# A change to a kernel

A Trainium2 kernel in raw Bass. Each change is traced through the code before it is run; then its result is given, and at the end why.

## The inputs

From the reference program:

~~~python
kernel_name = 'mk_seq_preln_d1_jaxref_r8_38cda3'
_drawn_inputs = setup_inputs
def setup_inputs(seed: int=0):
    np.random.seed(seed)
    _w = jnp.asarray
    def _L0_attn_setup():
        import jax, jax.numpy as jnp
        import numpy as np
        HEADS, D_MODEL, D_V = (16, 128, 64)
        D_K = D_MODEL // HEADS
        key = jax.random.key(seed)
        k1, k2, k3, k4, k5 = jax.random.split(key, 5)
        B, T = (2, 256)
        s = 1.0 / np.sqrt(D_MODEL)
        return {'x': jax.random.normal(k1, (B, T, D_MODEL), dtype=jnp.float32), 'Wq': jax.random.normal(k2, (D_MODEL, HEADS * D_K), dtype=jnp.float32) * s, 'Wk': jax.random.normal(k3, (D_MODEL, HEADS * D_K), dtype=jnp.float32) * s, 'Wv': jax.random.normal(k4, (D_MODEL, HEADS * D_V), dtype=jnp.float32) * s, 'Wo': jax.random.normal(k5, (HEADS * D_V, D_MODEL), dtype=jnp.float32) * (1.0 / np.sqrt(HEADS * D_V))}
    _L0_attn_in = _L0_attn_setup()
    def _L0_ffn_setup():
        import jax, jax.numpy as jnp
        import numpy as np
        NUM_EXPERTS = 8
        EXPERT_CAPACITY = 2.0
        key = jax.random.key(seed)
        k1, k2, k3, k4 = jax.random.split(key, 4)
        B, T, C, H, E = (4, 512, 128, 512, NUM_EXPERTS)
        x = jax.random.normal(k1, (B, T, C), jnp.float32)
        gate_w = jax.random.normal(k2, (C, E), jnp.float32) * 0.02
        w1 = jax.random.normal(k3, (E, C, H), jnp.float32) * 0.02
        w2 = jax.random.normal(k4, (E, H, C), jnp.float32) * 0.02
        return {'x': x, 'gate_w': gate_w, 'w1': w1, 'w2': w2}
    _L0_ffn_in = _L0_ffn_setup()
    _d = {'L0_attn_x': _L0_attn_in['x'], 'L0_attn_Wq': _L0_attn_in['Wq'], 'L0_attn_Wk': _L0_attn_in['Wk'], 'L0_attn_Wv': _L0_attn_in['Wv'], 'L0_attn_Wo': _L0_attn_in['Wo'], 'L0_ffn_gate_w': _L0_ffn_in['gate_w'], 'L0_ffn_w1': _L0_ffn_in['w1'], 'L0_ffn_w2': _L0_ffn_in['w2']}
    _x0 = _d['L0_attn_x']
    _d['L0_attn_x'] = jax.random.normal(jax.random.fold_in(jax.random.key(seed), 1), (16, 256, 128), dtype=_x0.dtype)
    del _x0
    return _d
def setup_inputs(seed=0):
    import zlib
    import numpy as np
    out = dict(_drawn_inputs(seed))
    spreads = {}
    factors = {'L0_ffn_gate_w': 5.358, 'L0_ffn_w1': 4.79, 'L0_ffn_w2': 4.711}
    for name, (base, spread) in spreads.items():
        noise = np.random.default_rng([zlib.crc32(name.encode()), seed]).standard_normal(out[name].shape)
        drawn = base * np.exp(spread * noise) if base else spread * noise
        out[name] = jnp.asarray(drawn.astype(out[name].dtype))
    for name, factor in factors.items():
        out[name] = (out[name] * factor).astype(out[name].dtype)
    return out
~~~

## The kernel

This version passes the check below. Parts that the changes do not touch are left out, as marked.

~~~python
import numpy as np
import concourse.bass as bass
from concourse import mybir
from contextlib import ExitStack
F32 = mybir.dt.float32
F32R = mybir.dt.float32r
BF16 = mybir.dt.bfloat16
U32 = mybir.dt.uint32
ALU = mybir.AluOpType
ACT = mybir.ActivationFunctionType
AX = mybir.AxisListType
P = 128
B, T, D = 16, 256, 128
TB = T // P
H, DK, DV = 16, 8, 64
HG = 4
G = H // HG
ROWS = P // HG
HALF = P // 2
UNITS = B * G
E, FF = 8, 512
CAP = 2 * T // E
# ... lines 23 to 25 left out
RING = 2
# ... lines 27 to 41 left out
def has(index, n):
    return not isinstance(index, int) or 0 <= index < n
def await_count(engine, sem, count):
    if not isinstance(count, int) or count > 0:
        engine.wait_ge(sem, count)
def bcast(ap, axis, n):
    ap = ap.unsqueeze(axis)
    shape = list(ap.shape)
    shape[axis] = n
    return ap.broadcast_to(shape)
def f32(ap):
    return ap.bitcast(F32)
def block_kernel(nc, x, w_q, w_k, w_v, w_o, gate_w, w1, w2, out):
    x_tiles = x.rearrange("b (t p) d -> p (b t) d", p=P)
    out_tiles = out.rearrange("b (t p) d -> p (b t) d", p=P)
    with ExitStack() as ctx:
# ... lines 58 to 61 left out
        def sem(name):
            return ctx.enter_context(nc.semaphore(name))
# ... lines 64 to 89 left out
        is_low = sb("is_low", [P, 2])
        hi_sign = sb("hi_sign", [P, 2])
# ... lines 92 to 105 left out
        with ExitStack() as early:
# ... lines 107 to 109 left out
            k_diag = [k_diag_even, sa("k_diag_odd", [P, G, HG, T], F32R)]
            qT = [sa(f"qT{r}", [P, G, T], F32R) for r in range(RING)]
# ... lines 112 to 114 left out
            v_odd = sa("v_odd", [P, TB, H * DV])
            v_sb = [sa("v_even", [P, TB, H * DV]), v_odd]
            wv_hi = sa("wv_hi", [P, H * DV], F32R)
            wv_lo = sa("wv_lo", [P, H * DV], F32R)
            qk_hi = sa("qk_hi", [P, 2, T], F32R)
            qk_lo = sa("qk_lo", [P, 2, T], F32R)
# ... lines 121 to 129 left out
            wo_sb = sa("wo_sb", [P, H * DV // P, D])
            wv_raw = sa("wv_raw", [P, H * DV])
            xT_hi = [sa(f"xT_hi{r}", [P, T], F32R) for r in range(RING)]
            xT_lo = [sa(f"xT_lo{r}", [P, T], F32R) for r in range(RING)]
            wqk_raw = sa("wqk_raw", [P, 2, H * DK])
            wqk_hi = sa("wqk_hi", [P, 2, H * DK], F32R)
            wqk_lo = sa("wqk_lo", [P, 2, H * DK], F32R)
# ... lines 137 to 149 left out
        q_rows = [nc.dram_tensor(f"q_rows{r}", [H, DK, 4, T], F32).ap() for r in range(RING)]
        k_rows = [nc.dram_tensor(f"k_rows{r}", [H, DK, 4, T], F32).ap() for r in range(RING)]
        tok_rows = nc.dram_tensor("tok_rows", [P, CAP], BF16).ap()
        s0_ps = ps("s0_ps", [P, HG, P])
        s1_ps = ps("s1_ps", [P, HG, T])
        t_ps = [ps(f"t_ps{r}", [P, 512]) for r in range(RING)]
        ctx_ps = ps("ctx_ps", [P, 2, T])
        misc_ps = [ps(f"misc_ps{r}", [P, 512]) for r in range(RING)]
        pick_ps = [misc_ps[0][:, :].rearrange("p (e s) -> p e s", e=E),
                   s0_ps[:, :, :].rearrange("p i (a s) -> p (i a) s", a=2)]
        h_ps = [s1_ps[:, 2 * r:2 * r + 2, :] for r in range(RING)]
        y_ps = t_ps[1][:, :].rearrange("p (q d) -> p q d", q=QB)
        side_ps = t_ps[0]
        out_ps = ctx_ps[:, :, :].rearrange("p t (a d) -> p t a d", a=2)
        last_halves = [to[:, 0:T].rearrange("p (a d) -> p a d", a=2) for to in (misc_ps[1], s1_ps[:, 0, :])]
        last_out_ps = [to.rearrange("p (t a d) -> p t a d", t=TB, a=2)
                       for to in (misc_ps[0][:, :], s0_ps[:, :, :].rearrange("p i q -> p (i q)"),
                                  t_ps[0][:, :], misc_ps[1][:, :])]
        last_place = [half for part in (xin_hi[0], xin_lo[0]) for half in
                      (part[:, 0:EP, :, :].rearrange("p e q s -> p e (q s)"),
# ... lines 170 to 176 stand in the diff
            return out_ps if b < LAST else last_out_ps[b - LAST]
        def place_of(b):
            return place[b % RING][:, :, :] if b < LAST else last_place[b - LAST]
        XPARTS = (0, 1, 4, 8, 12, 16)
        x_loaded = [sem(f"x_loaded{i}") for i in range(len(XPARTS) - 1)]
        wqk_loaded = sem("wqk_loaded")
        wv_loaded = sem("wv_loaded")
        wo_loaded = sem("wo_loaded")
        consts = sem("consts")
        consts2 = sem("consts2")
        zeroed = [sem(f"zeroed{r}") for r in range(RING)]
        halves = sem("halves")
# ... lines 189 to 192 left out
        stats1 = sem("stats1")
        var1_done = sem("var1_done")
        rstd1_done = sem("rstd1_done")
        xn1_ready = sem("xn1_ready")
        xT_done = sem("xT_done")
        xT_hi_done = sem("xT_hi_done")
        xT_ready = sem("xT_ready")
        qk_done = sem("qk_done")
        qk_hi_done = sem("qk_hi_done")
        qk_lo_done = sem("qk_lo_done")
        qk_stored = sem("qk_stored")
        zeroed_own = sem("zeroed_own")
# ... lines 205 to 211 stand in the diff
        v_done = sem("v_done")
        v_ready = sem("v_ready")
        s0_done = sem("s0_done")
        s1_done = sem("s1_done")
        max0 = sem("max0")
        max1 = sem("max1")
        exp0 = sem("exp0")
        exp1 = sem("exp1")
        filled0 = sem("filled0")
        inv0 = sem("inv0")
        inv1 = sem("inv1")
        normed = sem("normed")
# ... lines 224 to 268 left out
        y_lo_ready = sem("y_lo_ready")
        last_y_hi = sem("last_y_hi")
        last_y_ready = sem("last_y_ready")
        last_half_done = sem("last_half_done")
        last_half_added = sem("last_half_added")
        last_half_ready = sem("last_half_ready")
        place_ready = sem("place_ready")
        out_done = sem("out_done")
        out_hi_added = sem("out_hi_added")
        out_ready = sem("out_ready")
        stored = sem("stored")
        QK_STORES = 16 * 4
# ... lines 281 to 290 stand in the diff
            with engine.Fori(2, STATIC // 2) as pair:
                for k in range(2):
                    batch(pair * 2 + k, k)
            for b in range(STATIC, B):
                batch(b, b % 2)
        def at(u, units):
            return isinstance(u, int) and u in units
        block = ctx.enter_context(nc.Block())
        @block.sync
        def _(sp):
            def load_x(i):
                part = slice(XPARTS[i] * TB, XPARTS[i + 1] * TB)
                sp.dma_start(x_all[:, part, :], x_tiles[:, part, :]).then_inc(x_loaded[i], 16)
            def load_rows(b, groups, loaded, heads=range(HG)):
                sp.dma_start(f32(qT[b % RING][:, groups, :]),
                             q_rows[b % RING].rearrange("(j i) d r t -> (i d r) j t", j=G)[:, groups, :]).then_inc(loaded, 16)
                for i in heads:
                    sp.dma_start(f32(k_diag[b % RING][i * ROWS:(i + 1) * ROWS, groups, i, :]),
                                 k_rows[b % RING].rearrange("(j i) d r t -> i (d r) j t", j=G)[i][:, groups, :]).then_inc(loaded, 16)
            w2_parts = w2.rearrange("e (k p) c -> p e k c", p=P)
            load_x(0)
            sp.dma_start(wv_raw[:, :], w_v).then_inc(wv_loaded, 16)
            load_x(1)
            sp.dma_start(wo_sb[:, :, :], w_o.rearrange("(c p) n -> p c n", p=P)).then_inc(wo_loaded, 16)
            sp.dma_start(gate_sb[:, :], gate_w).then_inc(wo_loaded, 16)
            for b in range(B):
                sp.wait_ge(qk_hi_done, b + 1)
# ... lines 318 to 336 stand in the diff
                    load_rows(b, slice(1, G), qk_loaded)
                else:
                    load_rows(b, slice(0, G), qk_loaded)
                if b == 1:
                    for i in range(2, len(XPARTS) - 1):
                        load_x(i)
                if b == 4:
                    sp.dma_start(w1_raw[:, :, :], w1.rearrange("e c h -> c e h")).then_inc(w1_loaded, 16)
                if b == 6:
                    sp.dma_start(w2_first[:, :, :, :], w2_parts[:, 0:EP, :, :]).then_inc(w2_loaded, 16)
            rows = tok_rows.rearrange("(b e) s -> b (e s)", e=E)
            def store_toks(p):
                part = slice(p * HALF, (p + 1) * HALF)
                sp.wait_ge(row_ready[p], 1)
                sp.dma_start(tok_rows[part, :], tok_row[:, :]).then_inc(row_stored, 16)
                sp.wait_ge(row_stored, 16 * (p + 1))
            def load_toks(i):
                await_count(sp, pick_ready, (i - 1) * LB)
                if i < RING:
                    sp.wait_ge(qk_done, B)
                    sp.wait_ge(xT_done, B)
                    sp.wait_ge(wv_lo_done, 1)
                sp.dma_start(toks[i % RING][:, :, :],
                             bcast(rows[i * LB:(i + 1) * LB, :], 0, P)).then_inc(toks_loaded[i], 16)
# ... lines 361 to 363 left out
            sp.wait_ge(ctx_done, UNITS - G)
            sp.dma_start(w2_rest[:, :, :, :], w2_parts[:, EP:E, :, :]).then_inc(w2_loaded, 16)
# ... lines 366 to 370 left out
            with sp.Fori(0, LAST) as b:
                sp.wait_ge(out_ready, b + 1)
                sp.dma_start(out_tiles[:, bass.ds(b * TB, TB), :], x_all[:, bass.ds(b * TB, TB), :]).then_inc(stored, 16)
            for b in range(LAST, B - 1, 2):
                sp.wait_ge(out_ready, b + 1)
                sp.dma_start(out_tiles[:, b * TB:(b + 1) * TB, :], x_all[:, b * TB:(b + 1) * TB, :]).then_inc(stored, 16)
            sp.wait_ge(last_half_ready, 2)
            sp.dma_start(out_tiles[:, B * TB - 1:, :], x_all[:, B * TB - 1:, :]).then_inc(stored, 16)
            sp.wait_ge(stored, 16 * (B + 1))
        @block.gpsimd
        def _(pool):
# ... lines 382 to 404 left out
            def half_products():
                lower, upper = slice(0, HALF), slice(HALF, P)
                for rows, a in ((lower, 0), (upper, 1)):
                    nc.gpsimd.tensor_copy(half_masks[rows, 0, :], causal_halves[rows, a, :])
                    nc.gpsimd.tensor_copy(half_masks[rows, 1, :], causal_halves[rows, a, :])
# ... lines 410 to 422 left out
            def norm1_scale(b):
                pool.wait_ge(stats1, b + 1)
                nc.gpsimd.tensor_tensor(var1[:, :], mv1[:, :, 1], eps_sb[:, :], ALU.add).then_inc(var1_done, 1)
                pool.wait_ge(var1_done, b + 1)
                nc.gpsimd.tensor_tensor(rstd1[:, :], var1[:, :], neg_half[:, :], ALU.pow).then_inc(rstd1_done, 1)
            def norm_scale(b):
                pool.wait_ge(stats2, b + 1)
                nc.gpsimd.tensor_tensor(var2[:, :], mv2[:, :, 1], eps_sb[:, :], ALU.add).then_inc(var2_done, 1)
# ... lines 431 to 436 left out
            def batch(b, par):
                for j in range(G):
# ... lines 439 to 443 left out
                    if has(u, UNITS):
                        pool.wait_ge(inv0, u + 1)
                        await_count(pool, t_done, (u - 1) * 3)
                        nc.gpsimd.tensor_tensor(
                            probn[r][:, 0:HG * P].rearrange("p (i k) -> p i k", i=HG),
                            prob[r][:, 0:HG * P].rearrange("p (i k) -> p i k", i=HG),
                            bcast(inv[:, r, 0, :], 2, P), ALU.mult).then_inc(normed, 1)
                    if has(u, UNITS):
                        pool.wait_ge(inv1, u + 1)
                        nc.gpsimd.tensor_tensor(
                            probn[r][:, HG * P:].rearrange("p (i k) -> p i k", i=HG),
                            prob[r][:, HG * P:].rearrange("p (i k) -> p i k", i=HG),
                            bcast(inv[:, r, 1, :], 2, T), ALU.mult).then_inc(normed, 1)
            mask_shapes()
            norm1_scale(0)
            pool.wait_ge(rstd1_done, 1)
# ... lines 460 to 465 stand in the diff
                                        eps_sb[:, 0:1].broadcast_to([P, HG * T]), 0.0, None, ALU.mult).then_inc(zeroed[1], 1)
            nc.gpsimd.iota(tok_no[:, :], pattern=[[P, TB]], base=0, channel_multiplier=1,
                           allow_small_or_imprecise_dtypes=True).then_inc(numbered, 1)
            nc.gpsimd.iota(col_no[:, :], pattern=[[1, T]], base=0, channel_multiplier=0,
                           allow_small_or_imprecise_dtypes=True).then_inc(numbered, 1)
            batches(pool, batch)
            norm_scale(B - 2)
            for e in range(4):
                split_w1(e)
            norm_scale(B - 1)
            for e in range(4, E):
                split_w1(e)
# ... lines 478 to 483 left out
        def _(act):
            act.dma_start(wqk_raw[:, 0, :], w_q).then_inc(wqk_loaded, 16)
            act.dma_start(wqk_raw[:, 1, :], w_k).then_inc(wqk_loaded, 16)
            act.wait_ge(wqk_loaded, 32)
            for w in range(2):
                nc.scalar.activation(wqk_hi[:, w, :], wqk_raw[:, w, :], ACT.Copy,
                                     scale=(DK ** -0.5 if w == 0 else 1.0)).then_inc(w_hi, 1)
            def zero_keys(r, j, done):
                act.wait_ge(consts, 4)
                nc.scalar.activation(k_diag[r][:, j, :, :].rearrange("p i t -> p (i t)"),
                                     eps_sb[:, 0:1].broadcast_to([P, HG * T]), ACT.Copy, scale=0.0).then_inc(done, 1)
            def repeat_weights():
                act.wait_ge(w_hi, 2)
                for w in range(2):
# ... lines 498 to 503 stand in the diff
            def split_qk(b):
                act.wait_ge(qk_done, b + 1)
                await_count(act, qk_stored, QK_STORES * b)
                nc.scalar.activation(qk_hi[:, :, :], misc_ps[0][:, :].rearrange("p (a t) -> p a t", a=2),
                                     ACT.Copy).then_inc(qk_hi_done, 1)
            def copy_values(w, q, vb, source=misc_ps[0]):
                act.wait_ge(v_done, w + 1)
                await_count(act, ctx_done, w - q - G)
                nc.scalar.activation(v_sb[vb][:, q % 2, (q // 2) * 512:(q // 2 + 1) * 512],
                                     source[:, :], ACT.Copy).then_inc(v_ready, 1)
            def exps(r, block_, scores, keys, first, done):
# ... lines 515 to 518 left out
                last.then_inc(done, 1)
            def copy_turned(w, rm):
                act.wait_ge(t_done, w * 3 + 1)
                await_count(act, ctx_done, w - 1)
                nc.scalar.activation(probT[rm][:, 0:512], t_ps[rm][:, :], ACT.Copy).then_inc(t_act, 1)
            def copy_turned_late(w, rm):
                act.wait_ge(t_done, w * 3 + 2)
                nc.scalar.activation(probT[rm][:, 512:1024], t_ps[1 - rm][:, :], ACT.Copy).then_inc(t_act, 1)
            def copy_xg(b):
                act.wait_ge(xn2_ready, b + 1)
                nc.scalar.activation(xg_hi[:, bass.ds(b * TB, TB), :], xn2[:, :, :], ACT.Copy).then_inc(xg_hi_done, 1)
            def copy_sums(b):
# ... lines 531 to 533 left out
                nc.scalar.activation(xn2[:, :, :].rearrange("p t d -> p (t d)"), misc_ps[1][:, 0:T],
                                     ACT.Copy).then_inc(sums_copied, 1)
            def split_w1(ep):
                pair = slice(2 * ep, 2 * ep + 2)
# ... lines 538 to 541 left out
                nc.scalar.activation(w1_hi[:, pair, :], w1_raw[:, pair, :], ACT.Copy).then_inc(w1_hi_done, 1)
# ... lines 543 to 545 left out
            def copy_xin(b):
# ... lines 547 to 551 left out
                nc.scalar.activation(xin_hi[b // QB % RING][:, :, b % QB, :], pick_ps[b % RING],
                                     ACT.Copy).then_inc(xin_hi_ready, 1)
# ... lines 554 to 557 left out
            def split_y(m):
# ... lines 559 to 563 left out
                nc.scalar.activation(y_parts[m // QB % RING][:, :, m % EP, 0, :], y_sb[m % RING][:, :, :],
                                     ACT.Copy).then_inc(y_hi_ready, 1)
            def batch(b, par):
                for j in range(G):
# ... lines 568 to 573 left out
                    if at(u, (1,)):
                        copy_values(1, 1, 0, misc_ps[1])
# ... lines 576 to 594 left out
                    if j == 2 and has(b - 1, B):
                        copy_sums(b - 1)
                    if j == 1 and has(b - 2, B):
                        copy_xg(b - 2)
                    if at(u, (41,)):
                        weights(0)
                    if at(u, (W1_UNIT,)):
                        split_w1(0)
            repeat_weights()
            split_norms(0, 0)
            zero_keys(0, 0, zeroed_own)
            act.wait_ge(wv_loaded, 16)
# ... lines 607 to 616 stand in the diff
            act.wait_ge(max0, 1)
# ... lines 618 to 623 stand in the diff
            copy_turned(63, 1)
            copy_xin(2)
            copy_turned_late(63, 1)
            split_w1(1)
            copy_xin(3)
            nc.scalar.activation(holds_gelu[:, :], eps_sb[:, 0:1], ACT.Gelu)
            copy_xg(B - 2)
            for n in range(B + 2):
                for b in GATHERED_AT.get(n, ()):
                    copy_xin(b)
                m = n - 2
                if n < B:
                    if n == 0:
                        act.wait_ge(v_done, UNITS)
                    if n == 1:
                        act.wait_ge(wo_done, UNITS)
                        act.wait_ge(qk_stored, QK_STORES * B)
# ... lines 641 to 669 left out
        def _(dve):
# ... lines 671 to 680 left out
            def norm(dst, src, mv, rstd, done):
                for tb in range(TB):
                    last = nc.vector.tensor_scalar(dst[:, tb, :], src(tb), mv[:, tb, 0:1], rstd[:, tb:tb + 1],
                                                   ALU.subtract, ALU.mult)
                last.then_inc(done, 1)
            def split_qk_weights():
                dve.wait_ge(w_hi, 2)
                nc.vector.scalar_tensor_tensor(out=wqk_lo[:, 0, :], in0=wqk_raw[:, 0, :], scalar=DK ** -0.5,
                                               in1=f32(wqk_hi[:, 0, :]), op0=ALU.mult, op1=ALU.subtract).then_inc(w_lo, 1)
                nc.vector.tensor_tensor(wqk_lo[:, 1, :], wqk_raw[:, 1, :], f32(wqk_hi[:, 1, :]),
                                        ALU.subtract).then_inc(w_lo, 1)
            def sign_copies():
                dve.wait_ge(consts2, 1)
                for w, low in enumerate((ident[:, :].rearrange("p (a l c) -> p a l c", a=HG, l=2)[:, :, 1, :],
                                         ident[:, :].rearrange("p (a l c) -> p a l c", a=2 * HG, l=2)[:, :, 1, :])):
                    nc.vector.tensor_reduce(out=is_low[:, w:w + 1], in_=low, axis=AX.XY, op=ALU.add).then_inc(signs, 1)
                dve.wait_ge(signs, 2)
                nc.vector.tensor_scalar(hi_sign[:, :], is_low[:, :], -2.0, 1.0, ALU.mult, ALU.add).then_inc(signs, 1)
            def repeat_weights():
                dve.wait_ge(w_lo, 2)
                for w in range(2):
                    nc.vector.tensor_copy(own_w_lo[:, w, :].rearrange("p (i r d) -> p i r d", i=HG, r=4),
# ... lines 703 to 722 stand in the diff
                nc.vector.tensor_scalar(k_diag[r][:, j, :, :].rearrange("p i t -> p (i t)"),
                                        eps_sb[:, 0:1].broadcast_to([P, HG * T]), 0.0, None, ALU.mult).then_inc(zeroed[r], 1)
            def norm1(b):
                dve.wait_ge(rstd1_done, b + 1)
                await_count(dve, xT_done, b)
                norm(xn1, lambda tb: x_all[:, b * TB + tb, :], mv1, rstd1, xn1_ready)
            def split_norms(b, par, source=misc_ps[0]):
                dve.wait_ge(xT_hi_done, b + 1)
                nc.vector.tensor_tensor(xT_lo[par][:, :], source[:, 0:T], f32(xT_hi[par][:, :]),
                                        ALU.subtract).then_inc(xT_ready, 1)
            def split_qk(b):
                dve.wait_ge(qk_hi_done, b + 1)
                nc.vector.tensor_tensor(qk_lo[:, :, :], misc_ps[0][:, :].rearrange("p (a t) -> p a t", a=2),
                                        f32(qk_hi[:, :, :]), ALU.subtract).then_inc(qk_lo_done, 1)
            def add_x(b):
                tiles = bass.ds(b * TB, TB)
                if isinstance(b, int) and b == B - 1:
                    dve.wait_ge(wo_done, B * G)
                    source = misc_ps[1][:, 0:T]
                else:
                    dve.wait_ge(sums_turned, b + 1)
                    source = misc_ps[1][:, T:2 * T]
                nc.vector.tensor_tensor(x_all[:, tiles, :], source.rearrange("p (t d) -> p t d", t=TB),
                                        x_all[:, tiles, :], ALU.add).then_inc(x1_ready, 1)
# ... lines 747 to 755 left out
            def copy_gate(b, source):
                dve.wait_ge(gate_done, b + 1)
                nc.vector.tensor_copy(gate_logit[:, bass.ds(b * TB, TB), :],
                                      source[:, 0:TB * E].rearrange("p (t e) -> p t e", t=TB)).then_inc(gate_ready, 1)
            def copy_x2T(b, source):
                dve.wait_ge(x2T_done, b + 1)
                await_count(dve, gate_done, b)
                nc.vector.tensor_copy(xn2T[:, :], source[:, 0:T]).then_inc(x2T_ready, 1)
# ... lines 764 to 772 left out
            def copy_turned(w, rm):
                dve.wait_ge(t_done, w * 3 + 3)
                await_count(dve, ctx_done, w - 1)
                nc.vector.tensor_copy(probT[rm][:, 1024:1536], t_ps[rm][:, :]).then_inc(t_dve, 1)
            def shift_logits(p):
# ... lines 778 to 782 left out
                nc.vector.tensor_tensor(shifted[:, :, :], logits, bcast(neg_top[:, :], 2, E),
                                        ALU.add).then_inc(route[p], 1)
            def softmax(p):
                dve.wait_ge(weight_done[p], 1)
                nc.vector.tensor_reduce(out=total[:, :], in_=shifted[:, :, :], axis=AX.X, op=ALU.add).then_inc(route[p], 1)
# ... lines 788 to 792 left out
                for tb in range(TB):
                    last = nc.vector.tensor_tensor(
                        probs[:, tb, :, :], shifted[:, :, :].rearrange("p (b t) e -> p t b e", t=TB)[:, tb, :, :],
                        bcast(inv_total[:, :].rearrange("p (b t) -> p t b", t=TB)[:, tb, :], 2, E), ALU.mult)
                last.then_inc(route[p], 1)
            def copy_probs(p, source):
                dve.wait_ge(probsT_done[p], 1)
                nc.vector.tensor_copy(left[:, :], source).then_inc(rounds[p], 1)
            def top_round(p, s):
                k, part = s // 3, s % 3
                if part == 0:
                    dve.wait_ge(rounds[p], 2 * k + 1)
                    nc.vector.max(out=top8[:, k, :], in_=left[:, :]).then_inc(rounds[p], 1)
                if part == 1:
                    dve.wait_ge(rounds[p], 2 * k + 2)
                    nc.vector.max_index(top_at[:, k, :], top8[:, k, :], left[:, :]).then_inc(found[p], 1)
                if part == 2:
# ... lines 810 to 812 left out
            def tops(p):
# ... lines 814 to 819 left out
                nc.vector.tensor_copy(tok_twice[:, :, :], bcast(at_, 1, 2)).then_inc(twice_ready[p], 1)
                nc.vector.tensor_copy(prob_twice[:, :, :],
                                      bcast(top8[:, :, :].rearrange("p k s -> p (k s)"), 1, 2)).then_inc(twice_ready[p], 1)
            def slots(p):
                dve.wait_ge(twiceT_done[p], 1)
                for to, at_ in ((slot_tok, T), (slot_prob, T + HALF)):
                    by_pair = side_ps[:, at_:at_ + HALF].rearrange("p (b ep h) -> p h ep b", b=PASS, h=2)
                    for half in range(2):
                        rows = slice(half * CAP, (half + 1) * CAP)
                        nc.vector.tensor_copy(to[rows, :, p * PASS:(p + 1) * PASS],
                                              by_pair[rows, half, :, :]).then_inc(slots_ready[p], 1)
# ... lines 831 to 864 left out
            def add_out(b):
                tiles = slice(b * TB, (b + 1) * TB)
                dve.wait_ge(out_done, b + 1)
                nc.vector.tensor_tensor(x_all[:, tiles, :], out_ps_of(b)[:, :, 0, :], x_all[:, tiles, :],
                                        ALU.add).then_inc(out_hi_added, 1)
                dve.wait_ge(out_hi_added, b + 1)
                nc.vector.tensor_tensor(x_all[:, tiles, :], out_ps_of(b)[:, :, 1, :], x_all[:, tiles, :],
                                        ALU.add).then_inc(out_ready, 1)
            def scale_y(m):
# ... lines 874 to 879 left out
                nc.vector.tensor_tensor(y_sb[m % RING][:, :, :], y_ps, bcast(chances, 2, D), ALU.mult).then_inc(y_ready, 1)
            def last_y():
# ... lines 882 to 884 left out
                nc.vector.tensor_tensor(parts[:, :, EP - 1, 0, :], y_ps, bcast(chances, 2, D), ALU.mult).then_inc(last_y_hi, 1)
                dve.wait_ge(last_y_hi, 1)
                for q in range(QB):
                    nc.vector.scalar_tensor_tensor(out=parts[:, q, EP - 1, 1, :], in0=y_ps[:, q, :], scalar=chances[:, q:q + 1],
                                                   in1=f32(parts[:, q, EP - 1, 0, :]), op0=ALU.mult,
                                                   op1=ALU.subtract).then_inc(last_y_ready, 1)
            def add_last_half(tb):
                tile = x_all[:, (B - 1) * TB + tb, :]
                dve.wait_ge(last_half_done, tb + 1)
                nc.vector.tensor_tensor(tile, last_halves[tb][:, 0, :], tile, ALU.add).then_inc(last_half_added, 1)
                dve.wait_ge(last_half_added, tb + 1)
                nc.vector.tensor_tensor(tile, last_halves[tb][:, 1, :], tile, ALU.add).then_inc(last_half_ready, 1)
            def batch(b, par):
                for j in range(G):
# ... lines 899 to 909 left out
                    if has(u + 2, UNITS) and has(u + 1, UNITS):
                        nc.vector.tensor_copy(s0_ps[:, :, :], bcast(causal[:, :], 1, HG)).then_inc(filled0, 1)
                    if j == 0 and has(b - 3, B):
                        if at(u, (44,)):
                            dve.wait_ge(probsT_done[0], 1)
                        copy_gate(b - 3, misc_ps[0])
                        if at(u, (44,)):
                            copy_probs(0, misc_ps[0][0:HALF, T:2 * T])
# ... lines 918 to 928 left out
                    if j == 1 and has(b - 2, B):
                        copy_x2T(b - 2, misc_ps[0])
# ... lines 931 to 982 left out
            split_norms(1, 1, misc_ps[1])
# ... lines 984 to 987 left out
            nc.vector.tensor_copy(s0_ps[:, :, :], bcast(causal[:, :], 1, HG)).then_inc(filled0, 1)
# ... lines 989 to 1059 left out
                    await_count(dve, out_done, b - 1)
                    placing(b)
            for b in range(LAST, B - 1):
                add_out(b)
            for tb in range(TB):
                add_last_half(tb)
        @block.tensor
        def _(pe):
            pe.wait_ge(consts2, 3)
            def split_product(out_, w_h, w_l, x_h, x_l):
                nc.tensor.matmul(out_, w_h, x_h, start=True, stop=False)
                nc.tensor.matmul(out_, w_h, x_l, start=False, stop=False)
# ... lines 1072 to 1081 stand in the diff
                    last = nc.tensor.transpose(to[:, tb * P:(tb + 1) * P], xn1[:, tb, :], ident[:, :])
                last.then_inc(xT_done, 1)
            def queries_keys(xb):
                for w in range(2):
                    last = split_product(misc_ps[0][:, w * T:(w + 1) * T], wqk_hi[:, w, :], wqk_lo[:, w, :],
                                         xT_hi[xb][:, :], xT_lo[xb][:, :])
                last.then_inc(qk_done, 1)
            def values(q, xb, to=misc_ps[0]):
                toks = slice((q % 2) * P, (q % 2 + 1) * P)
                cols = slice((q // 2) * 512, (q // 2 + 1) * 512)
                split_product(to[:, :], xT_hi[xb][:, toks], xT_lo[xb][:, toks],
                              wv_hi[:, cols], wv_lo[:, cols]).then_inc(v_done, 1)
            def first_scores(q, kb):
                nc.tensor.matmul(s0_ps[:, :, :], qT[kb][:, q, 0:P], k_diag[kb][:, q, :, 0:P], start=False, stop=True,
                                 skip_group_check=True).then_inc(s0_done, 1)
            def second_scores(q, kb):
                tiles = ((slice(0, HALF), 0), (slice(HALF, P), 2))
                for half in range(2):
                    cols = slice(P + half * HALF, P + (half + 1) * HALF)
                    for rows, i in tiles:
                        nc.tensor.matmul(s1_ps[:, i:i + 2, cols], half_rows[rows, half, :],
                                         bcast(half_masks[rows, half, :], 1, 2),
                                         start=(half == 0), stop=False, skip_group_check=True)
                for rows, i in tiles:
                    last = nc.tensor.matmul(s1_ps[:, i:i + 2, :], qT[kb][rows, q, P:T], k_diag[kb][rows, q, i:i + 2, :],
                                            start=False, stop=True, skip_group_check=True)
                last.then_inc(s1_done, 1)
            def turn(w, rm):
# ... lines 1110 to 1112 left out
                for f in range(2):
                    await_count(pe, *((t_act, w * 2) if f == 0 else (t_dve, w)))
                    t = t_ps[rm if f == 0 else 1 - rm][:, :].rearrange("p (i q) -> p i q", i=2)
# ... lines 1116 to 1119 left out
            def turn_last(w, rm):
                pe.wait_ge(t_act, w * 2 + 1)
                q1 = probn[rm][:, HG * P:].rearrange("p (i k) -> p i k", i=HG)
                t = t_ps[rm][:, :].rearrange("p (i q) -> p i q", i=HG)
# ... lines 1124 to 1143 left out
            def project(w, g, r):
                if not (isinstance(w, int) and w >= UNITS - G):
                    for c in range(2):
                        last = nc.tensor.matmul(misc_ps[1][:, 0:T], wo_sb[:, 2 * g + c, :], ctxT[r][:, c, :],
# ... lines 1148 to 1151 left out
                for tb in range(TB):
                    for c in range(2):
                        last = nc.tensor.matmul(misc_ps[1][:, tb * D:(tb + 1) * D], ctxT[r][:, c, tb * P:(tb + 1) * P],
# ... lines 1155 to 1157 left out
            def gate(b, to):
                for tb in range(TB):
                    last = nc.tensor.matmul(to[:, tb * E:(tb + 1) * E], xn2T[:, tb * P:(tb + 1) * P],
                                            gate_sb[:, :], start=True, stop=True)
                last.then_inc(gate_done, 1)
            def turn_norms(b, to):
                for tb in range(TB):
                    last = nc.tensor.transpose(to[:, tb * P:(tb + 1) * P], xn2[:, tb, :], ident[:, :])
                last.then_inc(x2T_done, 1)
            def turn_sums(b):
                pe.wait_ge(sums_copied, b + 1)
                for tb in range(TB):
                    last = nc.tensor.transpose(misc_ps[1][:, T + tb * P:T + (tb + 1) * P], xn2[:, tb, :], ident[:, :])
                last.then_inc(sums_turned, 1)
            def turn_probs(p, to):
                pe.wait_ge(route[p], 5)
                for tb in range(TB):
                    last = nc.tensor.transpose(to[:, tb * P:(tb + 1) * P], probs[:, tb, :, :].rearrange("p b e -> p (b e)"),
# ... lines 1176 to 1182 left out
            def gather(b):
# ... lines 1184 to 1187 left out
                for tb in range(TB):
                    for part in (xg_hi, xg_lo):
                        last = nc.tensor.matmul(pick_ps[b % RING], part[:, b * TB + tb, :], pick[b % RING][:, tb, :],
                                                start=(tb == 0 and part is xg_hi), stop=(tb == TB - 1 and part is xg_lo))
                last.then_inc(pick_done, 1)
            def hidden(n, k):
# ... lines 1194 to 1203 left out
                for c in range(2):
                    at_ = slice((2 * (k % 2) + c) * P, (2 * (k % 2) + c + 1) * P)
                    xh = xin_hi[quarter % RING][:, e, :, :].rearrange("p b s -> p (b s)")
                    xl = xin_lo[quarter % RING][:, e, :, :].rearrange("p b s -> p (b s)")
                    to = h_ps[k % 2][:, c, :]
                    nc.tensor.matmul(to, w1_hi[:, e, at_], xh, start=True, stop=False)
                    nc.tensor.matmul(to, w1_hi[:, e, at_], xl, start=False, stop=False)
                    last = nc.tensor.matmul(to, w1_lo[:, e, at_], xh, start=False, stop=True)
# ... lines 1212 to 1230 left out
                        last = nc.tensor.matmul(out_ps_of(b)[:, tb, :, :], place_of(b)[:, ep, tb * P:(tb + 1) * P],
                                                y_parts[b // QB % RING][:, b % QB, ep, :, :],
                                                start=(ep == 0 and (b < LAST or tb == 0)), stop=(ep == EP - 1),
                                                skip_group_check=b >= LAST)
                return last
            def batch(b, par):
                for j in range(G):
                    u = b * G + j
                    r1, r2, rm = (j + 1) % RING, j % RING, (j + 1) % RING
                    if has(u + 1, UNITS):
                        await_count(pe, exp1, u + 1)
                        second_scores((j + 1) % G, par if j < 3 else 1 - par)
# ... lines 1243 to 1254 stand in the diff
                    if j == 3 and has(b + 2, B):
                        pe.wait_ge(xT_ready, b + 3)
                        await_count(pe, v_ready, u + 2)
                        queries_keys(par)
                    if j == 0 and has(b - 3, B):
                        pe.wait_ge(x2T_ready, b - 2)
                        pe.wait_ge(v_ready, u + 2 if has(u + 1, UNITS) else UNITS)
                        gate(b - 3, misc_ps[0])
                        if at(u, (44,)):
                            turn_probs(0, misc_ps[0][0:HALF, T:2 * T])
                    if has(u - 1, UNITS):
                        turn(u - 1, rm)
                    if j == 1 and has(b - 2, B):
# ... lines 1268 to 1270 left out
                        turn_norms(b - 2, misc_ps[0])
# ... lines 1272 to 1285 left out
                    if has(u + 2, UNITS):
                        if at(u, (2,)):
                            pe.wait_ge(group_loaded, 2 * QK_LOADS)
# ... lines 1289 to 1294 left out
                    if has(u + 2, UNITS):
                        w, q = u + 2, (j + 2) % G
                        xb = par if j < 2 else 1 - par
                        if at(u, (0,)):
                            pe.wait_ge(qk_lo_done, 2)
# ... lines 1300 to 1305 left out
                        if j == 1:
                            await_count(pe, x2T_ready, b - 1 if has(b - 2, B) else 0)
                        if j == 2 and has(b + 2, B):
                            pe.wait_ge(xT_ready, b + 3)
                        if j == 3 and has(b + 2, B):
                            pe.wait_ge(qk_lo_done, b + 3)
                        values(q, xb)
            turn_first_norms(0)
            pe.wait_ge(w_hi, 2)
            pe.wait_ge(w_lo, 2)
            pe.wait_ge(xT_ready, 1)
            queries_keys(0)
# ... lines 1318 to 1323 stand in the diff
            second_scores(0, 0)
            pe.wait_ge(xT_ready, 2)
            pe.wait_ge(qk_lo_done, 1)
            queries_keys(1)
            pe.wait_ge(w_hi, 3)
            pe.wait_ge(wv_lo_done, 1)
            values(0, 0, misc_ps[1])
            pe.wait_ge(group_loaded, QK_LOADS)
            pe.wait_ge(filled0, 1)
            first_scores(1, 0)
            batches(pe, batch)
            turn(63, 1)
# ... lines 1336 to 1429 left out
~~~

## The check

Each version is built for the chip and then run in the instruction-level simulator with its race detector on. The run must end, and the outputs must be finite and agree with the reference within bounds. A version can fail by a data race, a semaphore race, a deadlock, NaN or inf, wrong values, a read of memory that it has not written, or a refusal by the build. The simulator fills memory that was never written with NaN and refuses most reads of bytes that still belong to an earlier tile.

## Change 1, to the kernel above

~~~diff
--- before.py
+++ after.py
@@ -170,7 +170,7 @@
                        part[:, EP:E, :, :].rearrange("p e q s -> p e (q s)"))]
         own_w_hi, own_w_lo = [k_diag[1][:, 0, k, :].rearrange("p (w c) -> p w c", w=2) for k in range(2)]
         own_hi = k_diag[1][:, 0, 2:4, :]
-        own_ps = misc_ps[1][:, :].rearrange("p (w t) -> p w t", w=2)
+        own_ps = [misc_ps[1][:, 0:T], t_ps[0][:, 0:T]]
         def w2_of(e):
             return w2_first[:, e, :, :] if e < EP else w2_rest[:, e - EP, :, :]
         def out_ps_of(b):
@@ -205,7 +205,11 @@
         signs = sem("signs")
         own_w = sem("own_w")
         own_done = sem("own_done")
-        own_hi_done = sem("own_hi_done")
+        own_q_hi_done = sem("own_q_hi_done")
+        own_k_hi_done = sem("own_k_hi_done")
+        own_k_done = sem("own_k_done")
+        own_keys_ready = sem("own_keys_ready")
+        group_stored = sem("group_stored")
         own_ready = sem("own_ready")
         qk_loaded = sem("qk_loaded")
         group_loaded = sem("group_loaded")
@@ -281,10 +285,11 @@
         QK_LOADS = 16 * (1 + HG)
         Q_HI, Q_LO = (0, q_rows, slice(0, 2)), (0, q_rows, slice(2, 4))
         K_HI, K_LO = (1, k_rows, slice(0, 4, 2)), (1, k_rows, slice(1, 4, 2))
-        def store_rows(engine, b, source, rows):
+        def store_rows(engine, b, source, rows, heads=slice(0, H), done=qk_stored):
             w, to, copies = rows
-            engine.dma_start(to[b % RING].rearrange("h d r t -> (h d) r t")[:, copies, :],
-                             bcast(f32(source[:, w, :]), 1, 2)).then_inc(qk_stored, 16)
+            part = slice(heads.start * DK, heads.stop * DK)
+            engine.dma_start(to[b % RING].rearrange("h d r t -> (h d) r t")[part, copies, :],
+                             bcast(f32(source[part, w, :]), 1, 2)).then_inc(done, 16)
         def batches(engine, batch):
             for b in range(4):
                 batch(b, b % 2)
@@ -318,19 +323,27 @@
                 await_count(sp, qk_loaded, QK_LOADS * (b - 1))
                 if b in (2, 3):
                     sp.wait_ge(group_loaded, QK_LOADS * (b - 1))
-                store_rows(sp, b, qk_hi, Q_HI)
-                if b > 0:
+                if b == 0:
+                    group, rest = slice(HG, 2 * HG), slice(2 * HG, H)
+                    store_rows(sp, b, qk_hi, K_HI, group, group_stored)
+                    sp.wait_ge(qk_lo_done, b + 1)
+                    store_rows(sp, b, qk_lo, K_LO, group, group_stored)
+                    for source, rows in ((qk_hi, Q_HI), (qk_hi, K_HI), (qk_lo, Q_LO), (qk_lo, K_LO)):
+                        store_rows(sp, b, source, rows, rest)
+                    sp.wait_ge(group_stored, QK_STORES)
+                    sp.wait_ge(zeroed[b], 1)
+                    load_rows(b, slice(1, 2), group_loaded)
+                else:
+                    store_rows(sp, b, qk_hi, Q_HI)
                     store_rows(sp, b, qk_hi, K_HI)
-                sp.wait_ge(qk_lo_done, b + 1)
-                store_rows(sp, b, qk_lo, Q_LO)
-                if b > 0:
+                    sp.wait_ge(qk_lo_done, b + 1)
+                    store_rows(sp, b, qk_lo, Q_LO)
                     store_rows(sp, b, qk_lo, K_LO)
                 sp.wait_ge(qk_stored, QK_STORES * (b + 1))
                 if b < RING:
                     sp.wait_ge(zeroed[b], 3 + b)
                 await_count(sp, s1_done, G * (b - 1))
                 if b == 0:
-                    load_rows(b, slice(1, 2), group_loaded)
                     load_rows(b, slice(2, G), qk_loaded)
                 elif b == 1:
                     load_rows(b, slice(0, 1), group_loaded)
@@ -460,6 +473,7 @@
             half_products()
             norm1_scale(1)
             pool.wait_ge(w_hi, 3)
+            pool.wait_ge(own_ready, 1)
             nc.gpsimd.tensor_tensor(wv_lo[:, :], wv_raw[:, :], f32(wv_hi[:, :]), ALU.subtract).then_inc(wv_lo_done, 1)
             for j in range(2, G):
                 nc.gpsimd.tensor_scalar(k_diag[1][:, j, :, :].rearrange("p i t -> p (i t)"),
@@ -498,6 +512,16 @@
                     nc.scalar.activation(own_w_hi[:, w, :].rearrange("p (i r d) -> p i r d", i=HG, r=4),
                                          bcast(f32(wqk_hi[:, w, 0:HG * DK]).rearrange("p (i d) -> p i d", i=HG), 2, 4),
                                          ACT.Copy).then_inc(own_w, 1)
+            def split_own_keys():
+                act.wait_ge(own_done, 1)
+                act.wait_ge(signs, 3)
+                nc.scalar.activation(own_hi[:, 1, :], own_ps[1], ACT.Copy, scale=hi_sign[:, 1:2]).then_inc(own_k_hi_done, 1)
+            def own_keys():
+                act.wait_ge(own_k_done, 1)
+                for i in range(2, HG):
+                    rows = slice(i * ROWS, (i + 1) * ROWS)
+                    last = nc.scalar.activation(k_diag[0][rows, 0, i, :], f32(own_hi[rows, 1, :]), ACT.Copy)
+                last.then_inc(own_keys_ready, 1)
             def split_norms(b, par, source=misc_ps[0]):
                 act.wait_ge(xT_done, b + 1)
                 nc.scalar.activation(xT_hi[par][:, :], source[:, 0:T], ACT.Copy).then_inc(xT_hi_done, 1)
@@ -607,10 +631,13 @@
             nc.scalar.activation(wv_hi[:, :], wv_raw[:, :], ACT.Copy).then_inc(w_hi, 1)
             split_qk(0)
             act.wait_ge(qk_hi_done, 1)
-            store_rows(act, 0, qk_hi, K_HI)
+            store_rows(act, 0, qk_hi, Q_HI, slice(HG, 2 * HG), group_stored)
+            split_own_keys()
             act.wait_ge(qk_lo_done, 1)
-            store_rows(act, 0, qk_lo, K_LO)
+            store_rows(act, 0, qk_lo, Q_LO, slice(HG, 2 * HG), group_stored)
+            own_keys()
             zero_keys(0, 3, zeroed[0])
+            act.wait_ge(own_keys_ready, 1)
             act.wait_ge(own_ready, 1)
             zero_keys(1, 0, zeroed[1])
             split_norms(1, 1, misc_ps[1])
@@ -618,6 +645,7 @@
             exps(0, 0, s0_ps, P, 0, exp0)
             act.wait_ge(max1, 1)
             exps(0, 1, s1_ps, T, HG * P, exp1)
+            act.wait_ge(group_stored, QK_STORES)
             split_qk(1)
             copy_values(0, 0, 0, misc_ps[1])
             batches(act, batch)
@@ -703,20 +731,20 @@
                                           bcast(wqk_lo[:, w, 0:HG * DK].rearrange("p (i d) -> p i d", i=HG), 2, 4)
                                           ).then_inc(own_w, 1)
             def split_own():
-                dve.wait_ge(own_done, 1)
+                dve.wait_ge(own_done, 2)
                 dve.wait_ge(signs, 3)
-                for w in range(2):
-                    nc.vector.tensor_scalar(own_hi[:, w, :], own_ps[:, w, :], hi_sign[:, w:w + 1], None,
-                                            ALU.mult).then_inc(own_hi_done, 1)
-                dve.wait_ge(own_hi_done, 2)
+                nc.vector.tensor_scalar(own_hi[:, 0, :], own_ps[0], hi_sign[:, 0:1], None, ALU.mult).then_inc(own_q_hi_done, 1)
+                dve.wait_ge(own_k_hi_done, 1)
+                nc.vector.scalar_tensor_tensor(out=own_hi[:, 1, :], in0=own_ps[1], scalar=is_low[:, 1:2],
+                                               in1=f32(own_hi[:, 1, :]), op0=ALU.mult, op1=ALU.add).then_inc(own_k_done, 1)
+                dve.wait_ge(own_q_hi_done, 1)
+                nc.vector.scalar_tensor_tensor(out=qT[0][:, 0, :], in0=own_ps[0], scalar=is_low[:, 0:1],
+                                               in1=f32(own_hi[:, 0, :]), op0=ALU.mult, op1=ALU.add)
+                dve.wait_ge(own_k_done, 1)
                 dve.wait_ge(zeroed_own, 1)
-                nc.vector.scalar_tensor_tensor(out=qT[0][:, 0, :], in0=own_ps[:, 0, :], scalar=is_low[:, 0:1],
-                                               in1=f32(own_hi[:, 0, :]), op0=ALU.mult, op1=ALU.add)
-                for i in range(HG):
+                for i in range(2):
                     rows = slice(i * ROWS, (i + 1) * ROWS)
-                    last = nc.vector.scalar_tensor_tensor(out=k_diag[0][rows, 0, i, :], in0=own_ps[rows, 1, :],
-                                                          scalar=is_low[rows, 1:2], in1=f32(own_hi[rows, 1, :]),
-                                                          op0=ALU.mult, op1=ALU.add)
+                    last = nc.vector.tensor_copy(k_diag[0][rows, 0, i, :], f32(own_hi[rows, 1, :]))
                 last.then_inc(own_ready, 1)
             def zero_keys(r, j):
                 dve.wait_ge(consts, 4)
@@ -1072,10 +1100,9 @@
                 return nc.tensor.matmul(out_, w_l, x_h, start=False, stop=True)
             def own_queries_keys():
                 pe.wait_ge(own_w, 4)
-                for w in range(2):
-                    last = split_product(own_ps[:, w, :], own_w_hi[:, w, :], own_w_lo[:, w, :],
-                                         xT_hi[0][:, :], xT_lo[0][:, :])
-                last.then_inc(own_done, 1)
+                for w in (1, 0):
+                    split_product(own_ps[w], own_w_hi[:, w, :], own_w_lo[:, w, :],
+                                  xT_hi[0][:, :], xT_lo[0][:, :]).then_inc(own_done, 1)
             def turn_first_norms(b, to=misc_ps[0]):
                 pe.wait_ge(xn1_ready, b + 1)
                 for tb in range(TB):
@@ -1243,12 +1270,12 @@
                     if at(u, (0,)):
                         pe.wait_ge(v_ready, 1)
                         values(1, 0, misc_ps[1])
-                    if j == 3 and has(b - 1, B):
-                        turn_sums(b - 1)
                     if has(u - 2, UNITS):
                         w, g = u - 2, (j - 2) % G
                         vb = par if j >= 2 else 1 - par
                         contexts(w, g, vb, r2)
+                    if j == 3 and has(b - 1, B):
+                        turn_sums(b - 1)
                     if j == 2 and has(b + 2, B):
                         await_count(pe, v_ready, u + 2)
                         turn_first_norms(b + 2)
@@ -1318,6 +1345,7 @@
             own_queries_keys()
             nc.tensor.matmul(s0_ps[:, :, :], ident_bf[:, :], bcast(causal[:, :], 1, HG), start=True, stop=True)
             pe.wait_ge(own_ready, 1)
+            pe.wait_ge(own_keys_ready, 1)
             first_scores(0, 0)
             turn_first_norms(1, misc_ps[1])
             pe.wait_ge(halves, 10)
~~~

### Trace

1. Hunks in order.
- `own_ps` becomes two tiles: queries in `misc_ps[1][:, 0:T]`, keys in `t_ps[0][:, 0:T]`.
- Five semaphores replace `own_hi_done`.
- `store_rows` takes heads and a semaphore.
- SP, b = 0: heads 4-7 are stored on `group_stored` and loaded early. Heads 8-15 go on `qk_stored`. Heads 0-3 are no longer stored.
- Pool waits `own_ready` before `wv_lo`.
- ACT gains `split_own_keys` and `own_keys`. Its stores become queries of heads 4-7. New waits stand before `zero_keys(1, 0)` and `split_qk(1)`.
- DVE `split_own` is rebuilt.
- PE computes keys first with two increments, moves `turn_sums` behind `contexts`, and waits `own_keys_ready`.

2. Banks of `own_ps`. Each half is [128, 256] fp32, 1 KiB, in its own bank. PE raises `own_done` to 1 after keys and 2 after queries. ACT waits 1 and reads only `t_ps[0]`, while PE may still write `misc_ps[1]`: different banks. DVE waits 2, reads `misc_ps[1]`, then waits `own_k_hi_done` before reading `t_ps[0]`, so ACT has finished there. The Trainium skill's PSUM page calls even two reads of one bank and quadrant by two engines a collision; this wait separates them.

3. Who writes these banks next? `turn_first_norms(1, misc_ps[1])` follows PE's wait on `own_ready`, and `turn` into `t_ps[0]` comes later still. `own_ready` rides on DVE's last copy, behind both PSUM reads in a strict FIFO queue. An earlier hidden use of `t_ps[0]` is not visible; none of the printed prologue touches it.

4. Values. For keys, ACT writes hi times sign (+1 or -1) into `own_hi[:, 1, :]`. DVE adds `is_low * own_ps[1]`: hi rows keep hi, low rows become ps - hi. That matches the old formula. The in-place update names identical addresses for input and output. Queries follow the same formula into `qT[0][:, 0, :]` after `own_q_hi_done`. The copies then place rows 0-31 and 32-63 on DVE, and 64-95 and 96-127 on ACT (`range(2, HG)`). All four heads are covered, at legal start partitions. The ACT scale is a [128, 1] operand, which the engine takes. Its writer is DVE, closed by `act.wait_ge(signs, 3)`.

5. Same-engine reads after writes. `own_hi` key rows are written with `own_k_done`, and both copiers wait for it. DVE's key update waits `own_k_hi_done`, the query update waits `own_q_hi_done`.
Are the `k_diag[0][:, 0]` zeros ordered before the placed blocks? DVE waits `zeroed_own`. ACT does not. Its zero is its own earlier instruction, and `own_keys` waits `own_k_done`, which follows `own_k_hi_done`, which comes from an ACT instruction issued after the zero. ACT is strict FIFO, so that chain puts the zero first.

6. PE's `first_scores(0, 0)` waits both `own_ready` and `own_keys_ready`. `zero_keys(1, 0)` overwrites `own_hi` and `own_w_hi/lo`. It waits `own_keys_ready` for ACT's reads and `own_ready` for DVE's, the latter implying `own_done` 2 for PE's weight reads.

7. Store counts for b = 0. `group_stored`: SP K_HI and K_LO, ACT Q_HI and Q_LO, 4 x 16 = 64 = `QK_STORES`. `qk_stored`: four rest stores, 64. Partitions are 32:64 and 64:128 of (h d), heads 4-7 and 8-15. The loads read group 1 (heads 4-7) and groups 2-3 (heads 8-15). Heads 0-3 of batch 0 are read from DRAM by no printed load, so nothing unwritten is fetched. At b = 2, all heads are stored again.

8. Overwrite of `qk_hi`/`qk_lo` by batch 1. ACT waits `group_stored` 64, and `split_qk(1)` waits `qk_stored` 64. DVE's `split_qk(1)` waits `qk_hi_done` 2, behind both. Closed for all eight stores.

9. `sp.wait_ge(zeroed[b], 1)` before loading group 1: can another increment meet it? The later threshold is 3. ACT contributes `zero_keys(0, 3, zeroed[0])`; the other two must be slots 1 and 2, by DVE's `zero_keys(r, j)`, whose calls are left out. ACT's increment comes after its waits on `qk_lo_done` 1 and `own_k_done` 1, both DVE increments. If DVE zeroes slot 1 before slot 2 and before either of those, slot 1's increment is always first. That call order is among the left-out lines and stays an open risk. The zeroing needs only `consts`, and nothing printed places it late.

10. Does `group_loaded` change? b = 0 gives 5 x 16 = 80 and b = 1 another 80, as before. The first batch is now issued earlier, before the rest of batch 0's completion is awaited.

11. Cycles at the start. ACT order: `split_qk(0)` (needs `qk_done` 1), Q_HI store, `split_own_keys` (needs `own_done` 1 and signs), wait `qk_lo_done`, store, `own_keys`. PE issues `queries_keys(0)` and `own_queries_keys` without needing those.
If DVE runs `split_own` before `split_qk(0)`, it needs only `own_k_hi_done`, which ACT gives before its `qk_lo_done` wait. In the opposite order it needs `qk_hi_done`, already given. Both finish.
Pool's wait on `own_ready` comes after `half_products` and `norm1_scale(1)`. PE needs `wv_lo_done` only after passing its own wait on `own_ready`. No printed DVE step ahead of `own_ready` needs Pool's later work.

12. `turn_sums` moved. At u = 7 PE now does `contexts(5)`, then `turn_sums(0)`. Contexts needs copies of unit 5, turned by PE in iteration 6. ACT's printed epilogue takes unit 63 after the loop, so iteration u copies unit u - 1, and unit 5 is copied in iteration 6. DVE's `add_x` waiting for `sums_turned` would block this if its unit 5 copy stood behind it; its loop body is left out, but the same pattern puts that copy one iteration earlier. At u = 63 `contexts(61)` precedes `turn_sums(14)` in the same way. `contexts` is not printed, but its output is by name in `ctx_ps`, apart from `misc_ps[1]`, and `turn_sums` keeps its wait on `sums_copied`.

13. Weighing. No certain fault is found. The riskiest access is the early load into `k_diag[0][:, 1]`. It is covered by `sp.wait_ge(zeroed[b], 1)`, provided that slot 1's zero is the first increment. If it were not, a semaphore race or a data race could come. DVE order around the moved `turn_sums` is the lesser risk. The forecast is a pass.

Verdict before the run: it passes the check (chance of passing: 77 in 100).

### Result

The version passed the check. It also gave the right result on a Trainium2 chip.

## Why change 1 passed

A near version failed with a data race:

~~~text
RaceCondition: Single-core race (core 0)
WRITE(qk_hi) without proper synchronization with prior op READ(qk_hi) that updates group_stored to 32, but this WRITE only waited on group_stored >= 16. The prior op is SDMA packets on HWDGE queue of Activation (qActDynamicHW) engines 0,1,2,3,4,5,6,7,8,9,10,11,12,13,14,15 (#2 on engine 0).
Prior Instruction I-878 : ACT DMACopy wait:S[qk_hi_done]>=1 out=[dt.float32@q_rows0_set+32768:[[1024, 32], [256, 2], [1, 256]]] in=[dt.float32@qk_hi_set+16384:[[512, 32], [0, 2], [1, 256]]] queue=qActDynamicHW mode=Copy oob_is_err=True cce_op=AluOpType.bypass single_packet=False ant_dge_precooked=True  update:S[group_stored]+=16
[cut]
~~~

From that version to this one:

~~~diff
--- before.py
+++ after.py
@@ -646,4 +646,5 @@
             act.wait_ge(max1, 1)
             exps(0, 1, s1_ps, T, HG * P, exp1)
+            act.wait_ge(group_stored, QK_STORES)
             split_qk(1)
             copy_values(0, 0, 0, misc_ps[1])
~~~

The easiest break is batch 1 overwriting `qk_hi` and `qk_lo` while batch 0's heads 4-7 are still being stored. Those four DMAs now count on `group_stored`, passed as the `done` argument of `store_rows`. The four stores of heads 8-15 alone bring `qk_stored` to 4 x 16 = 64, the value that `await_count(act, qk_stored, QK_STORES * b)` asks for at b = 1. SP waits for `group_stored`, but only after it has issued those four, so `qk_stored` 64 proves nothing about ACT's two stores of the group.

The line that closes it is `act.wait_ge(group_stored, QK_STORES)` before `split_qk(1)`. It asks for all 64, so every group store has landed. DVE's write of `qk_lo` follows through `qk_hi_done` 2.

The near version lacks only that line. Its message names the pair: a WRITE of `qk_hi` against I-878, whose source offset 16384 is 32 rows of 512, i.e. heads 4-7. This is ACT's `store_rows(act, 0, qk_hi, Q_HI, slice(HG, 2 * HG), group_stored)`. The write was ordered only after `group_stored` 16, and this read ends at 32.

Before the change, every batch 0 store counted on `qk_stored`, so the same 64 covered them all. The rule comes from the message and agrees with the Trainium skill's DMA page: only the full completion count shows that a DMA's data has landed.

The trace in hindsight. The forecast was right. Step 8 decided it, with step 7's count: 64 on each semaphore, both awaited before the overwrite.

Step 11 is false in "it needs only `own_k_hi_done`". `split_own` also waits `own_done` 2, `signs` 3, `own_q_hi_done` 1, `own_k_done` 1 and `zeroed_own` 1. The order is still free of a cycle, since ACT issues `zero_keys(0, 0, zeroed_own)` before its stores.

Step 9 rested on left-out DVE calls for which slot raises `zeroed[0]` first; the pass settles for the simulator that the wait for 1 is good. Steps 11 and 12 leaned on left-out DVE order, and step 12 on the unprinted body of `contexts`; the pass shows no deadlock or race there. The chip result is a separate run with right values.

To carry over. When some DMAs of a shared source buffer are moved to a new semaphore, recount what the old semaphore still covers, and check that every later overwrite of the buffer is also ordered behind the moved DMAs that the old one no longer covers, as here by a wait for the new one's full count, its own or one that it follows through other semaphores.
